# Vision transformer block: patch embedding, causal attention, ternary-weight feed-forward, residuals

A Trainium2 kernel in raw Bass, and a series of changes to it. Each change is traced through the code, then its result is given.

The kernel embeds 592 tokens, normalises them, runs 16 heads as 8 pairs over six groups of at most three images, then applies the output projection and a ternary-weight feed-forward layer. Five engine queues are written by hand in raw blocks, and named semaphores with running counts are the ordering between them. `steps` runs pair 0 with an integer j, pairs 1 to 6 in a `Fori` loop with a register j, and then integers 7 and 8; step j computes scores for pair j and attends for pair j - 1. The eight PSUM banks are reused by phase: B[2:4] hold value products and later transposed probabilities, B[4:6] attended values, B[6:8] transposed tokens and then projections. Most float32 operands, though not those of `scores` and `attend`, are split into high and low float32r parts, so that each of their products is a sum of several matmuls.

## The inputs

The reference program's inputs, by name, type and shape:

~~~text
x: float32 [16, 3, 96, 96]
L0_tok_W: float32 [256, 768]
L0_tok_b: float32 [256]
L0_tok_cls_token: float32 [1, 1, 256]
L0_tok_pos_embed: float32 [1, 37, 256]
L0_attn_W_Q: float32 [16, 64, 256]
L0_attn_W_K: float32 [16, 64, 256]
L0_attn_W_V: float32 [16, 64, 256]
L0_attn_W_O: float32 [16, 256, 64]
L0_attn_b_Q: float32 [16, 64]
L0_attn_b_K: float32 [16, 64]
L0_attn_b_V: float32 [16, 64]
L0_attn_b_O: float32 [256]
L0_ffn_W1: float32 [1024, 256]
L0_ffn_b1: float32 [1024]
L0_ffn_W2: float32 [256, 1024]
L0_ffn_b2: float32 [256]
~~~

## The kernel

This version passes the check below.

~~~python
import concourse.bass as bass
from concourse import mybir
from contextlib import ExitStack
from itertools import zip_longest
F32 = mybir.dt.float32
F32R = mybir.dt.float32r
ALU = mybir.AluOpType
ACT = mybir.ActivationFunctionType
AX = mybir.AxisListType
IMAGES, SEQ, DIM = 16, 37, 256
TOKENS = IMAGES * SEQ
PATCH_DIM = 3 * 16 * 16
KP = PATCH_DIM // 128
KD = DIM // 128
HEADS, HEAD_DIM = 16, 64
PAIRS = HEADS // 2
FF = 1024
FT = FF // 128
TILES = [(t, min(128, TOKENS - t)) for t in range(0, TOKENS, 128)]
NT = len(TILES)
PER_GROUP = 128 // SEQ
GROUP = PER_GROUP * SEQ
GROUPS = [(g, min(GROUP, TOKENS - g)) for g in range(0, TOKENS, GROUP)]
NG = len(GROUPS)
UNITS = 2 * NG
UW = GROUP + 1
HALF = TOKENS // 2
ZHALF = [(0, 3 * GROUP), (3 * GROUP, TOKENS)]
FFN_CHUNKS = [(0, 256, 0, 2), (256, TOKENS, 2, NT)]
PASSES_AT = [(3, 1), (2, 2), (2, 2), (2, 2), (2, 2), (2, 2), (0, 0)]
VALUES_AT = 3
SPLIT_AT = (1, 2)
EARLY = 4
KEYS_AT = (4, 5)
EPS = 1e-5
SCALE = float(HEAD_DIM) ** -0.5
HIDDEN_KEY = -1e5 / SCALE
OTHER_IMAGE = -1e30
def vit_block(nc, xw, wqk, wv, wo, w1, w2, bias_cols, bias_rows, tok_bias, cls, pos, out):
    with ExitStack() as ctx:
        def sb(name, shape, dt=F32):
            return ctx.enter_context(nc.sbuf_tensor(name, shape, dt))
        def overlay(*specs):
            def size(spec):
                n = 1
                for d in spec[1][1:]:
                    n *= d
                return n
            held = max(range(len(specs)), key=lambda i: size(specs[i]))
            tensors = {}
            for i, spec in enumerate(specs):
                if i != held:
                    with nc.sbuf_tensor(*spec) as tensors[i]:
                        pass
            tensors[held] = sb(*specs[held])
            return [tensors[i] for i in range(len(specs))]
        def sem(name):
            return ctx.enter_context(nc.semaphore(name))
        XW = [128, KP, TOKENS + DIM]
        xw_sb, attn = overlay(("xw_sb", XW, F32), ("attn", [128, 3 * UNITS * UW], F32))
        xw_hi, z_hi = overlay(("xw_hi", XW, F32R), ("z_hi", [128, PAIRS * TOKENS], F32R))
        xw_lo, V, h_lo = overlay(("xw_lo", XW, F32R), ("V", [128, NG, FF], F32), ("h_lo", [128, FT, TOKENS], F32R))
        wqk_sb, h_hi = overlay(("wqk_sb", [128, (PAIRS + 1) * KD * 256], F32), ("h_hi", [128, FT, TOKENS], F32R))
        wv_sb = sb("wv_sb", [128, KD, FF])
        wv_split, z_lo = overlay(("wv_split", [128, 2 * KD, FF], F32R), ("z_lo", [128, PAIRS * TOKENS], F32R))
        wv_hi, wv_lo = wv_split[:, 0:KD, :], wv_split[:, KD:2 * KD, :]
        wo_sb = sb("wo_sb", [128, PAIRS * DIM])
        w1_sb, wo_hi = overlay(("w1_sb", [128, KD * FF], F32), ("wo_hi", [128, PAIRS * DIM], F32R))
        w2_sb, wo_lo = overlay(("w2_sb", [128, FT * DIM], F32), ("wo_lo", [128, PAIRS * DIM], F32R))
        cols = sb("cols", [128, 4 * 8])
        rows = sb("rows", [128, 2 * DIM])
        pos_sb, xn = overlay(("pos_sb", [SEQ, DIM], F32), ("xn", [128, NT, DIM], F32))
        first_sb = sb("first_sb", [SEQ, DIM])
        ident = sb("ident", [128, 128])
        first_hi, first_lo = sb("first_hi", [SEQ, DIM], F32R), sb("first_lo", [SEQ, DIM], F32R)
        onehot, pt = overlay(("onehot", [SEQ, TOKENS], F32R), ("pt", [GROUP, 4 * UW], F32))
        mask = sb("mask", [GROUP, UW])
        ones = sb("ones", [128, 128])
        power = sb("power", [128, 1])
        wqk_hi = [sb(f"wqk_hi{n}", [128, KD * 256], F32R) for n in range(2)]
        wqk_lo = [sb(f"wqk_lo{n}", [128, KD * 256], F32R) for n in range(2)]
        w1q, w2q = sb("w1q", [128, KD * FF], F32R), sb("w2q", [128, FT * DIM], F32R)
        below = wv_sb[:, :, :].rearrange("p k n -> p (k n)")
        absum = sb("absum", [128, 2])
        gate = sb("gate", [128, 4])
        h0 = sb("h0", [128, NT, DIM])
        h1 = sb("h1", [128, NT, DIM])
        stat = sb("stat", [128, NT, 6])
        mv = sb("mv", [128, NT, 2])
        ve = sb("ve", [128, NT])
        rs0, rs1 = sb("rs0", [128, NT]), sb("rs1", [128, NT])
        rt0, rt1 = sb("rt0", [128, NT]), sb("rt1", [128, NT])
        XC = GROUP * NG
        xn_hi, xn_lo = sb("xn_hi", [128, KD, XC], F32R), sb("xn_lo", [128, KD, XC], F32R)
        V = V[0:GROUP, :, :]
        Vp = [sb(f"Vp{n}", [GROUP, NG, 128]) for n in range(2)]
        HR = max(b - a for a, b, _, _ in FFN_CHUNKS)
        qk, late = overlay(("qk", [128, 4 * TOKENS], F32), ("late", [128, 2 * HR + NT * DIM], F32))
        QT = [qk[:, n * TOKENS:(n + 1) * TOKENS] for n in (0, 1)]
        KT = [qk[:, n * TOKENS:(n + 1) * TOKENS] for n in (2, 3)]
        hr = [late[:, n * HR:(n + 1) * HR] for n in range(2)]
        y = late[:, 2 * HR:].rearrange("p (i n) -> p i n", n=DIM)
        by_unit = attn[0:GROUP, :].rearrange("p (a u c) -> p a u c", a=3, c=UW)
        P = [by_unit[:, 0], by_unit[:, 1]]
        SM = by_unit[:, 2]
        nmax = sb("nmax", [GROUP, UNITS])
        rsum = sb("rsum", [GROUP, UNITS])
        rinv = sb("rinv", [GROUP, UNITS])
        PT = [pt[:, n * 2 * UW:(n + 1) * 2 * UW].rearrange("p (h q) -> p h q", h=2) for n in range(2)]
        B = [ctx.enter_context(nc.psum_tensor(f"bank{n}", [128, 512], F32)) for n in range(8)]
        S_BANK, T_BANK, Z_BANK, J_BANK = B[0:2], B[2:4], B[4:6], B[6:8]
        XT_BANK = [B[6:8], [B[3], B[5]]]
        O_BANK = [B[6], B[7], B[0], B[1], B[2]]
        U_BANK = [B[4], B[6], B[7]]
        D_BANK = [B[0], B[1], B[2], B[3], B[5]]
        ld_xw = [sem(f"ld_xw{k}") for k in range(KP)]
        ld_small, ld_cols, ld_rows = sem("ld_small"), sem("ld_cols"), sem("ld_rows")
        ld_wqk, ld_wv, ld_wo, ld_w1, ld_w2 = (sem(f"ld_{n}") for n in ("wqk", "wv", "wo", "w1", "w2"))
        filled = sem("filled")
        consts_ready = sem("consts_ready")
        zeros_ready = sem("zeros_ready")
        add_ready = sem("add_ready")
        xwh_done, xw_ready = sem("xwh_done"), sem("xw_ready")
        fh_done, first_ready = sem("fh_done"), sem("first_ready")
        woh_done, wo_ready = sem("woh_done"), sem("wo_ready")
        emb_done = sem("emb_done")
        h_ready = sem("h_ready")
        stat_done, mv_done, ve_ready = sem("stat_done"), sem("mv_done"), sem("ve_ready")
        pow_done, nt_a, rstd_ready = sem("pow_done"), sem("nt_a"), sem("rstd_ready")
        xn_done = sem("xn_done")
        xt_done = sem("xt_done")
        xh_done, xn_ready = sem("xh_done"), sem("xn_ready")
        wvh_done, wv_ready = sem("wvh_done"), sem("wv_ready")
        wqh_done, wq_ready = sem("wqh_done"), sem("wq_ready")
        abs_done, total_done, gam_done, gate_done, gate_ready = (
            sem(n) for n in ("abs_done", "total_done", "gam_done", "gate_done", "gate_ready"))
        below_done, wff_ready = sem("below_done"), sem("wff_ready")
        v_done = sem("v_done")
        va_ready, vd_ready = sem("va_ready"), sem("vd_ready")
        vp_ready = sem("vp_ready")
        proj_done = sem("proj_done")
        q_ready, k_ready = sem("q_ready"), sem("k_ready")
        s_done, sm_ready, exp_done = sem("s_done"), sem("sm_ready"), sem("exp_done")
        inv_ready, p_ready = sem("inv_ready"), sem("p_ready")
        t_done = sem("t_done")
        pt_ready = [sem("pt_even_ready"), sem("pt_odd_ready")]
        z_done, z_ready = [sem("z0_done"), sem("z1_done")], [sem("z0_ready"), sem("z1_ready")]
        zh_done = [sem("zh0_done"), sem("zh1_done")]
        hb0_ready, hb1_ready = sem("hb0_ready"), sem("hb1_ready")
        o_done = sem("o_done")
        f1_done, relu_done, hh_done, ff_ready = sem("f1_done"), sem("relu_done"), sem("hh_done"), sem("ff_ready")
        f2_done, y_ready, stored = sem("f2_done"), sem("y_ready"), sem("stored")
        block = ctx.enter_context(nc.Block())
        def cols_of(group_units, j):
            return cols[:, bass.ds(group_units * 8 + j, 1)]
        def steps(eng, step):
            step(0, 0)
            with eng.Fori(0, PAIRS // 2 - 1) as twice:
                step(twice * 2 + 1, 1)
                step(twice * 2 + 2, 0)
            step(PAIRS - 1, 1)
            step(PAIRS, 0)
        def count(eng, value):
            if not isinstance(value, int):
                eng.lower_val(value)
            return value
        def has(j, lo, hi):
            return lo <= j < hi if isinstance(j, int) else True
        @block.sync
        def _(sp):
            for k in range(KP):
                sp.dma_start(xw_sb[:, k, :], xw[k]).then_inc(ld_xw[k], 16)
            sp.dma_start(pos_sb[:, :], pos).then_inc(ld_small, 16)
            sp.dma_start(first_sb[0:1, :], cls).then_inc(ld_small, 16)
            sp.dma_start(first_sb[1:SEQ, :], tok_bias.broadcast_to([SEQ - 1, DIM])).then_inc(ld_small, 16)
            sp.dma_start(wv_sb[:, :, :], wv).then_inc(ld_wv, 16)
            sp.dma_start(cols[:, :], bias_cols).then_inc(ld_cols, 16)
            sp.dma_start(rows[:, :], bias_rows.broadcast_to([128, 2 * DIM])).then_inc(ld_rows, 16)
            sp.dma_start(w1_sb[:, :], w1).then_inc(ld_w1, 16)
            sp.dma_start(w2_sb[:, :], w2).then_inc(ld_w2, 16)
            sp.dma_start(wqk_sb[:, 0:PAIRS * KD * 256], wqk).then_inc(ld_wqk, 16)
            sp.dma_start(wo_sb[:, :], wo).then_inc(ld_wo, 16)
            def step(j, par):
                if has(j, 0, PAIRS):
                    read, copied = count(sp, j), count(sp, 16 * j)
                    sp.wait_ge(va_ready, NG)
                    if has(j, 1, PAIRS):
                        sp.wait_ge(z_ready[1], read)
                        sp.wait_ge(vp_ready, copied)
                    else:
                        sp.wait_ge(vd_ready, NG)
                    sp.dma_start(Vp[par][:, :, :], V[:, :, bass.ds(j * 128, 128)]).then_inc(vp_ready, 16)
            steps(sp, step)
            for i, (t, n) in enumerate(TILES):
                sp.wait_ge(y_ready, i + 1)
                sp.dma_start(out[t:t + n, :], y[0:n, i, :]).then_inc(stored, 16)
            sp.wait_ge(stored, 16 * NT)
        @block.gpsimd
        def _(pool):
            pool.memset(onehot[:, :].bitcast(F32), 0.0).then_inc(filled, 1)
            pool.memset(ident[:, :], 0.0).then_inc(filled, 1)
            pool.memset(mask[:, :], 0.0).then_inc(filled, 1)
            pool.memset(power[:, :], -0.5).then_inc(filled, 1)
            pool.wait_ge(filled, 4)
            pool.affine_select(out=onehot[:, :], in_=onehot[:, :].bitcast(F32), compare_op=ALU.not_equal, fill=1.0, base=0,
                               pattern=[[0, IMAGES], [-1, SEQ]], channel_multiplier=1).then_inc(consts_ready, 1)
            pool.affine_select(out=ident[:, :], in_=ident[:, :], compare_op=ALU.not_equal, fill=1.0, base=0,
                               pattern=[[-1, 128]], channel_multiplier=1).then_inc(consts_ready, 1)
            mk = mask[:, 0:GROUP]
            pool.affine_select(out=mk, in_=mk, compare_op=ALU.is_ge, fill=HIDDEN_KEY, base=0,
                               pattern=[[-1, GROUP]], channel_multiplier=1).then_inc(filled, 1)
            pool.wait_ge(filled, 5)
            pool.affine_select(out=mk, in_=mk, compare_op=ALU.is_ge, fill=OTHER_IMAGE, base=0,
                               pattern=[[-SEQ, PER_GROUP], [0, SEQ]], channel_multiplier=1).then_inc(filled, 1)
            pool.wait_ge(filled, 6)
            pool.affine_select(out=mk, in_=mk, compare_op=ALU.is_ge, fill=OTHER_IMAGE, base=SEQ - 1,
                               pattern=[[SEQ, PER_GROUP], [0, SEQ]], channel_multiplier=-1).then_inc(consts_ready, 1)
            def inverse_root(i, rs):
                pool.wait_ge(ve_ready, i + 1)
                t = i % NT
                n = TILES[t][1]
                pool.tensor_tensor(rs[0:n, t:t + 1], ve[0:n, t:t + 1], power[0:n, :], ALU.pow).then_inc(pow_done, 1)
            for i in range(NT):
                inverse_root(i, rs0)
            pool.wait_ge(ld_rows, 16)
            for i, (t, n) in enumerate(TILES):
                pool.wait_ge(h_ready, i + 1)
                pool.wait_ge(xn_done, i + 1)
                pool.tensor_tensor(h0[0:n, i, :], h0[0:n, i, :], rows[0:n, 0:DIM], ALU.add).then_inc(hb0_ready, 1)
            pool.wait_ge(wff_ready, 2)
            pool.wait_ge(woh_done, 1)
            pool.tensor_tensor(wo_lo[:, :], wo_sb[:, :], wo_hi[:, :].bitcast(F32),
                               ALU.subtract).then_inc(wo_ready, 1)
            def step(j, par):
                if has(j, 0, PAIRS):
                    for half, units, n in ((0, slice(0, 6), GROUP), (1, slice(6, 10), GROUP), (1, slice(10, 12), SEQ)):
                        pool.wait_ge(inv_ready, 2 * j + half + 1)
                        pool.wait_ge(exp_done, 12 * j + units.stop)
                        p = P[par][0:n, units, 0:n]
                        pool.tensor_tensor(p, p, rinv[0:n, units].unsqueeze(2).broadcast_to(list(p.shape)),
                                           ALU.mult).then_inc(p_ready, 1)
            steps(pool, step)
            for i, (t, n) in enumerate(TILES):
                inverse_root(NT + i, rs1)
            for i, (t, n) in enumerate(TILES):
                pool.wait_ge(h_ready, NT + i + 1)
                pool.wait_ge(xn_done, NT + i + 1)
                pool.tensor_tensor(h1[0:n, i, :], h1[0:n, i, :], rows[0:n, DIM:2 * DIM], ALU.add).then_inc(hb1_ready, 1)
        def transposed_hi(act, i):
            t, n = TILES[i % NT]
            act.wait_ge(xt_done, i + 1)
            bank = XT_BANK[i // NT][i % 2]
            act.activation(xn_hi[:, :, t:t + n], bank[:, 0:2 * 128].rearrange("p (k t) -> p k t", k=2)[:, :, 0:n],
                           ACT.Copy, scale=-0.5).then_inc(xh_done, 1)
        def relus(act, c, f0, f1):
            t0, t1, _, _ = FFN_CHUNKS[c]
            for f in range(f0, f1):
                act.wait_ge(f1_done, c * FT + f + 1)
                if c * FT + f >= 2:
                    act.wait_ge(ff_ready, c * FT + f - 1)
                act.activation(hr[f % 2][:, 0:t1 - t0], U_BANK[(c * FT + f) % 3][:, 0:t1 - t0], ACT.Relu,
                               bias=cols[:, 24 + f:25 + f]).then_inc(relu_done, 1)
        @block.scalar
        def _(act):
            for k in range(KP):
                act.wait_ge(ld_xw[k], 16)
                act.activation(xw_hi[:, k, :], xw_sb[:, k, :], ACT.Copy).then_inc(xwh_done, 1)
            act.wait_ge(ld_wv, 16)
            for k in range(KD):
                act.activation(wv_hi[:, k, :], wv_sb[:, k, :], ACT.Copy).then_inc(wvh_done, 1)
            for i, (t, n) in enumerate(TILES):
                act.wait_ge(stat_done, i + 1)
                act.activation(h0[0:n, i, :], B[i][0:n, 0:DIM], ACT.Copy).then_inc(h_ready, 1)
                if i >= 2:
                    transposed_hi(act, i - 2)
            for m in range(2):
                act.wait_ge((ld_w1, ld_w2)[m], 16)
                if m:
                    act.wait_ge(abs_done, m)
                else:
                    act.wait_ge(wv_ready, KD)
                act.activation(below, (w1_sb, w2_sb)[m][:, :], ACT.Abs,
                               accum_out=absum[:, m:m + 1]).then_inc(abs_done, 1)
            def values_a(g):
                act.wait_ge(v_done, 2 * g + 1)
                act.activation(V[:, g, 0:512], B[(2 * g) % 4][0:GROUP, :], ACT.Copy).then_inc(va_ready, 1)
            for g in range(NG - 1):
                if g < 2:
                    transposed_hi(act, NT - 2 + g)
                values_a(g)
            def queries(j, par, c):
                n = count(act, 4 * j + c + 1)
                act.wait_ge(ld_cols, 16)
                act.wait_ge(proj_done, n)
                act.activation(QT[par][:, c * HALF:(c + 1) * HALF], J_BANK[c][:, 0:HALF], ACT.Identity,
                               bias=cols_of(0, j)).then_inc(q_ready, 1)
            queries(0, 0, 0)
            queries(0, 0, 1)
            act.wait_ge(wff_ready, 1)
            act.wait_ge(ld_wo, 16)
            act.activation(wo_hi[:, :], wo_sb[:, :], ACT.Copy).then_inc(woh_done, 1)
            def attended_hi(j, half):
                a, b = ZHALF[half]
                n = count(act, j + 1)
                act.wait_ge(ld_cols, 16)
                act.wait_ge(z_done[half], n)
                act.activation(z_hi[:, bass.ds(j * TOKENS + a, b - a)], Z_BANK[half][:, 0:b - a], ACT.Identity,
                               bias=cols_of(2, j)).then_inc(zh_done[half], 1)
            def step(j, par):
                for g, (t, n) in enumerate(GROUPS):
                    if has(j, 1, PAIRS + 1) and g % 2:
                        act.wait_ge(t_done, 6 * (j - 1) + g + 1)
                        act.activation(PT[1][0:n, :, 0:n],
                                       T_BANK[1][0:n, 0:2 * UW].rearrange("p (h q) -> p h q", h=2)[:, :, 0:n],
                                       ACT.Copy).then_inc(pt_ready[1], 1)
                    if g == 1 and has(j, 0, PAIRS - 1):
                        queries(j + 1, 1 - par, 0)
                    if has(j, 0, PAIRS):
                        for h in range(2):
                            u = 2 * g + h
                            act.wait_ge(sm_ready, 12 * j + u + 1)
                            act.activation(P[par][0:n, u, 0:n], SM[0:n, u, 0:n], ACT.Exp, bias=nmax[0:n, u:u + 1],
                                           scale=-1.0, accum_out=rsum[0:n, u:u + 1]).then_inc(exp_done, 1)
                    if isinstance(j, int) and j == 0 and g == VALUES_AT:
                        values_a(NG - 1)
                    if g == 2 and has(j, 0, PAIRS - 1):
                        queries(j + 1, 1 - par, 1)
                if has(j, 1, PAIRS + 1):
                    attended_hi(j - 1, 0)
                    attended_hi(j - 1, 1)
            steps(act, step)
            for i in range(NT - 2):
                transposed_hi(act, NT + i)
            relus(act, 0, 0, FT // 2)
            transposed_hi(act, 2 * NT - 2)
            relus(act, 0, FT // 2, FT)
            transposed_hi(act, 2 * NT - 1)
            relus(act, 1, 0, FT)
        def hidden(dve, c, f0, f1):
            t0, t1, _, _ = FFN_CHUNKS[c]
            for f in range(f0, f1):
                n = c * FT + f + 1
                r = hr[f % 2][:, 0:t1 - t0]
                dve.wait_ge(relu_done, n)
                dve.tensor_copy(h_hi[:, f, t0:t1], r).then_inc(hh_done, 1)
                dve.wait_ge(hh_done, n)
                dve.tensor_tensor(h_lo[:, f, t0:t1], r, h_hi[:, f, t0:t1].bitcast(F32),
                                  ALU.subtract).then_inc(ff_ready, 1)
        @block.vector
        def _(dve):
            dve.memset(ones[:, :], 1.0).then_inc(zeros_ready, 1)
            dve.memset(wqk_sb[:, PAIRS * KD * 256:], 0.0).then_inc(zeros_ready, 1)
            for k in range(KD):
                dve.memset(xn_hi[:, k, TOKENS:].bitcast(F32), 0.0).then_inc(zeros_ready, 1)
                dve.memset(xn_lo[:, k, TOKENS:].bitcast(F32), 0.0).then_inc(zeros_ready, 1)
            dve.memset(rsum[:, :], 1.0).then_inc(zeros_ready, 1)
            for n, free in enumerate((*pt_ready, *z_ready)):
                dve.memset(rinv[:, n:n + 1], 1.0).then_inc(free, 1)
            for k in range(KP):
                dve.wait_ge(xwh_done, k + 1)
                dve.tensor_tensor(xw_lo[:, k, :], xw_sb[:, k, :], xw_hi[:, k, :].bitcast(F32),
                                  ALU.subtract).then_inc(xw_ready, 1)
            dve.wait_ge(ld_small, 48)
            dve.tensor_tensor(first_sb[:, :], first_sb[:, :], pos_sb[:, :], ALU.add).then_inc(add_ready, 1)
            dve.wait_ge(add_ready, 1)
            dve.tensor_copy(first_hi[:, :], first_sb[:, :]).then_inc(fh_done, 1)
            dve.wait_ge(fh_done, 1)
            dve.tensor_tensor(first_lo[:, :], first_sb[:, :], first_hi[:, :].bitcast(F32),
                              ALU.subtract).then_inc(first_ready, 1)
            for k in range(KD):
                dve.wait_ge(wvh_done, k + 1)
                dve.tensor_tensor(wv_lo[:, k, :], wv_sb[:, k, :], wv_hi[:, k, :].bitcast(F32),
                                  ALU.subtract).then_inc(wv_ready, 1)
            def variance(i, src):
                t = i % NT
                n = TILES[t][1]
                dve.wait_ge(emb_done if i < NT else h_ready, i + 1)
                dve.bn_stats(stat[0:n, t, :], src).then_inc(stat_done, 1)
                yield
                dve.wait_ge(stat_done, i + 1)
                dve.bn_aggr(mv[0:n, t, :], stat[0:n, t, :]).then_inc(mv_done, 1)
                yield
                dve.wait_ge(mv_done, i + 1)
                dve.tensor_scalar(ve[0:n, t:t + 1], mv[0:n, t, 1:2], EPS, None, ALU.add).then_inc(ve_ready, 1)
                yield
            def normalise(i, h, rs, rt):
                t = i % NT
                n = TILES[t][1]
                r, w, v = rs[0:n, t:t + 1], rt[0:n, t:t + 1], ve[0:n, t:t + 1]
                dve.wait_ge(pow_done, i + 1)
                dve.scalar_tensor_tensor(w, r, r, v, ALU.mult, ALU.mult).then_inc(nt_a, 1)
                yield
                dve.wait_ge(nt_a, i + 1)
                dve.scalar_tensor_tensor(w, w, -3.0, r, ALU.add, ALU.mult).then_inc(rstd_ready, 1)
                yield
                dve.wait_ge(rstd_ready, i + 1)
                if i < NT:
                    dve.wait_ge(h_ready, i + 1)
                else:
                    dve.wait_ge(xt_done, i - NT + 1)
                dve.tensor_scalar(xn[0:n, t, :], h[0:n, t, :], mv[0:n, t, 0:1], w,
                                  ALU.subtract, ALU.mult).then_inc(xn_done, 1)
                yield
            def together(*chains):
                for parts in zip_longest(*chains):
                    pass
            def transposed_lo(i):
                t, n = TILES[i % NT]
                dve.wait_ge(xh_done, i + 1)
                src = XT_BANK[i // NT][i % 2][:, 0:2 * 128].rearrange("p (k t) -> p k t", k=2)[:, :, 0:n]
                dve.scalar_tensor_tensor(xn_lo[:, :, t:t + n], src, -0.5, xn_hi[:, :, t:t + n].bitcast(F32),
                                         ALU.mult, ALU.subtract).then_inc(xn_ready, 1)
            def split_pair(j, par):
                src = wqk_sb[:, bass.ds(j * (KD * 256), KD * 256)]
                dve.tensor_copy(wqk_hi[par][:, :], src).then_inc(wqh_done, 1)
                yield
                dve.wait_ge(wqh_done, j + 1)
                dve.tensor_tensor(wqk_lo[par][:, :], src, wqk_hi[par][:, :].bitcast(F32),
                                  ALU.subtract).then_inc(wq_ready, 1)
                yield
            for i in range(NT + 1):
                together(*([variance(i, B[i][0:TILES[i][1], 0:DIM])] if i < NT else []),
                         *([normalise(i - 1, h0, rs0, rt0)] if i else []))
                if 2 <= i < NT:
                    transposed_lo(i - 2)
            def ternary(m):
                src, dst = ((w1_sb, w1q), (w2_sb, w2q))[m]
                if m == 0:
                    dve.wait_ge(abs_done, 2)
                else:
                    dve.wait_ge(wff_ready, 1)
                dve.tensor_scalar(below, src[:, :], gate[:, 2 + m:3 + m], None, ALU.is_lt).then_inc(below_done, 1)
                dve.wait_ge(below_done, m + 1)
                dve.scalar_tensor_tensor(dst[:, :], src[:, :], gate[:, m:m + 1], below,
                                         ALU.is_gt, ALU.subtract).then_inc(wff_ready, 1)
            def values_b(g):
                dve.wait_ge(v_done, 2 * g + 2)
                dve.tensor_copy(V[:, g, 512:1024], B[(2 * g + 1) % 4][0:GROUP, :]).then_inc(vd_ready, 1)
            for g in range(NG - 1):
                if g < 2:
                    transposed_lo(NT - 2 + g)
                values_b(g)
                if g == 0:
                    dve.wait_ge(ld_wqk, 16)
                    together(split_pair(0, 0), split_pair(1, 1))
                if g == 1:
                    dve.wait_ge(total_done, 1)
                    dve.tensor_scalar(gate[:, 0:2], Z_BANK[0][:, 0:2], 1.0 / (DIM * FF), EPS,
                                      ALU.mult, ALU.add).then_inc(gam_done, 1)
                    dve.wait_ge(gam_done, 1)
                    dve.tensor_scalar(gate[:, 2:4], gate[:, 0:2], -0.5, None, ALU.mult).then_inc(gate_done, 1)
                    dve.wait_ge(gate_done, 1)
                    dve.tensor_scalar(gate[:, 0:2], gate[:, 0:2], 0.5, None, ALU.mult).then_inc(gate_ready, 1)
                    dve.wait_ge(gate_ready, 1)
                if g in (1, 2):
                    ternary(g - 1)
            def keys(j, par, c):
                dve.wait_ge(proj_done, 4 * j + c + 3)
                if isinstance(j, int) and j == 0 and c == 0:
                    dve.wait_ge(ld_cols, 16)
                dve.tensor_scalar(KT[par][:, c * HALF:(c + 1) * HALF], J_BANK[c][:, 0:HALF],
                                  cols_of(1, j), None, ALU.add).then_inc(k_ready, 1)
            keys(0, 0, 0)
            keys(0, 0, 1)
            def inverse_sums(j, half):
                u = slice(6 * half, 6 * half + 6)
                dve.wait_ge(exp_done, 12 * j + 6 * half + 6)
                if has(j, 1, PAIRS):
                    dve.wait_ge(p_ready, 3 * j - 2 + 2 * half)
                dve.reciprocal(rinv[:, u], rsum[:, u]).then_inc(inv_ready, 1)
            def masked_scores(j, g):
                t, n = GROUPS[g]
                for h in range(2):
                    u = 2 * g + h
                    if has(j, 1, PAIRS):
                        dve.wait_ge(exp_done, 12 * (j - 1) + u + 1)
                    n_done = count(dve, 12 * j + u + 1)
                    dve.wait_ge(consts_ready, 3)
                    dve.wait_ge(s_done, n_done)
                    dve.tensor_tensor_reduce(
                        out=SM[0:n, u, 0:n], in0=S_BANK[h][0:n, 0:n], in1=mask[0:n, 0:n], scale=-SCALE,
                        scalar=1e38, op0=ALU.add, op1=ALU.min, accum_out=nmax[0:n, u:u + 1],
                    ).then_inc(sm_ready, 1)
            def even_transposed(j, g):
                n = GROUPS[g][1]
                dve.wait_ge(t_done, 6 * j + g + 1)
                dve.tensor_copy(PT[0][0:n, :, 0:n],
                                T_BANK[0][0:n, 0:2 * UW].rearrange("p (h q) -> p h q", h=2)[:, :, 0:n]
                                ).then_inc(pt_ready[0], 1)
            def step(j, par):
                split = iter(())
                for g in range(NG):
                    if g in (2, 4) and has(j, 1, PAIRS + 1):
                        even_transposed(j - 1, g)
                    if has(j, 0, PAIRS):
                        masked_scores(j, g)
                    if g == SPLIT_AT[0] and has(j, 0, PAIRS - 1):
                        dve.wait_ge(proj_done, 4 * (j + 1))
                        if has(j, 0, PAIRS - 2):
                            split = split_pair(j + 2, par)
                    if g in SPLIT_AT:
                        next(split, None)
                    if g in KEYS_AT and has(j, 0, PAIRS - 1):
                        keys(j + 1, 1 - par, KEYS_AT.index(g))
                    if g == 3 and has(j, 0, PAIRS):
                        inverse_sums(j, 0)
                    if g == VALUES_AT and isinstance(j, int) and j == 0:
                        values_b(NG - 1)
                if has(j, 0, PAIRS):
                    inverse_sums(j, 1)
                if has(j, 1, PAIRS + 1):
                    attended_lo(j - 1, 0)
                if has(j, 0, PAIRS):
                    even_transposed(j, 0)
                if has(j, 1, PAIRS + 1):
                    attended_lo(j - 1, 1)
            def attended_lo(j, half):
                a, b = ZHALF[half]
                at = bass.ds(j * TOKENS + a, b - a)
                n = count(dve, j + 1)
                dve.wait_ge(ld_cols, 16)
                dve.wait_ge(zh_done[half], n)
                dve.scalar_tensor_tensor(z_lo[:, at], Z_BANK[half][:, 0:b - a], cols_of(2, j), z_hi[:, at].bitcast(F32),
                                         ALU.add, ALU.subtract).then_inc(z_ready[half], 1)
            steps(dve, step)
            def residual(i):
                t, n = TILES[i]
                dve.wait_ge(o_done, i + 1)
                dve.wait_ge(hb0_ready, i + 1)
                dve.tensor_tensor(h1[0:n, i, :], O_BANK[i][0:n, 0:DIM], h0[0:n, i, :], ALU.add).then_inc(h_ready, 1)
            for i in range(NT):
                residual(i)
                together(variance(NT + i, h1[0:TILES[i][1], i, :]))
                if i >= 2:
                    transposed_lo(NT + i - 2)
                together(normalise(NT + i, h1, rs1, rt1))
            hidden(dve, 0, 0, FT // 2)
            transposed_lo(2 * NT - 2)
            hidden(dve, 0, FT // 2, FT)
            transposed_lo(2 * NT - 1)
            hidden(dve, 1, 0, FT)
            for i, (t, n) in enumerate(TILES):
                dve.wait_ge(f2_done, i + 1)
                dve.wait_ge(hb1_ready, i + 1)
                dve.tensor_tensor(y[0:n, i, :], D_BANK[i][0:n, 0:DIM], h1[0:n, i, :], ALU.add).then_inc(y_ready, 1)
        @block.tensor
        def _(pe):
            mm = nc.tensor.matmul
            def finish(passes):
                for _ in passes:
                    pass
            def embed(i, k):
                t, n = TILES[i]
                for m, (a, b) in enumerate(((xw_hi, xw_hi), (xw_hi, xw_lo), (xw_lo, xw_hi))):
                    mm(B[i][0:n, 0:DIM], a[:, k, t:t + n], b[:, k, TOKENS:], start=(k == 0 and m == 0), stop=False)
            def transposes(i):
                t, n = TILES[i % NT]
                pe.wait_ge(xn_done, i + 1)
                if i % NT >= 2:
                    pe.wait_ge(xn_ready, i - 1)
                bank = XT_BANK[i // NT][i % 2]
                for k in range(KD):
                    last = nc.tensor.transpose(bank[:, k * 128:k * 128 + n], xn[0:n, i % NT, k * 128:k * 128 + 128],
                                               ident[0:n, 0:n])
                last.then_inc(xt_done, 1)
            def values(g):
                for half in range(2):
                    if 2 * g + half >= 4:
                        pe.wait_ge((va_ready, vd_ready)[half], g - 1)
                    c = slice(half * 512, half * 512 + 512)
                    terms = [(k, a, b) for k in range(KD) for a, b in ((xn_hi, wv_hi), (xn_hi, wv_lo), (xn_lo, wv_hi))]
                    for m, (k, a, b) in enumerate(terms):
                        last = mm(B[(2 * g + half) % 4][0:GROUP, :], a[:, k, g * GROUP:(g + 1) * GROUP], b[:, k, c],
                                  start=(m == 0), stop=(m == len(terms) - 1))
                        if m == len(terms) - 1:
                            last.then_inc(v_done, 1)
                        yield
            for k in range(EARLY):
                pe.wait_ge(xw_ready, k + 1)
                for i in range(NT):
                    embed(i, k)
            for i, (t, n) in enumerate(TILES):
                for k in range(EARLY, KP):
                    if i == 0:
                        pe.wait_ge(xw_ready, k + 1)
                    embed(i, k)
                if i == 0:
                    pe.wait_ge(first_ready, 1)
                    pe.wait_ge(consts_ready, 2)
                mm(B[i][0:n, 0:DIM], onehot[:, t:t + n], first_hi[:, :], start=False, stop=False)
                mm(B[i][0:n, 0:DIM], onehot[:, t:t + n], first_lo[:, :], start=False, stop=True).then_inc(emb_done, 1)
                if i >= 2:
                    transposes(i - 2)
            pe.wait_ge(zeros_ready, 7)
            pe.wait_ge(wv_ready, KD)
            pe.wait_ge(h_ready, NT)
            for g in range(NG - 1):
                pe.wait_ge(xn_ready, min(NT, g + 1))
                finish(values(g))
                if g < 2:
                    transposes(NT - 2 + g)
                if g == 1:
                    pe.wait_ge(abs_done, 2)
                    mm(Z_BANK[0][:, 0:2], ones[:, :], absum[:, :], start=True, stop=True).then_inc(total_done, 1)
            def projection(j, par):
                for c in range(4):
                    what, half = c // 2, c % 2
                    if c == 0:
                        pe.wait_ge(wq_ready, j + 1)
                    if what:
                        pe.wait_ge(q_ready, 2 * j + half + 1)
                    elif has(j, 1, PAIRS):
                        pe.wait_ge(k_ready, 2 * j + half - 1)
                    tok = slice(half * HALF, (half + 1) * HALF)
                    terms = [(k, a, b) for k in range(KD) for a, b in
                             ((wqk_hi[par], xn_hi), (wqk_hi[par], xn_lo), (wqk_lo[par], xn_hi))]
                    for m, (k, a, b) in enumerate(terms):
                        w = slice(k * 256 + what * 128, k * 256 + what * 128 + 128)
                        last = mm(J_BANK[half][:, 0:HALF], a[:, w], b[:, k, tok],
                                  start=(m == 0), stop=(m == len(terms) - 1))
                        if m == len(terms) - 1:
                            last.then_inc(proj_done, 1)
                        yield
            finish(projection(0, 0))
            def scores(j, par, g):
                t, n = GROUPS[g]
                if g == 0:
                    pe.wait_ge(q_ready, 2 * j + 2)
                    pe.wait_ge(k_ready, 2 * j + 2)
                for h in range(2):
                    if g >= 1 or has(j, 1, PAIRS):
                        read = count(pe, 12 * j + 2 * g + h - 1)
                        if g == NG - 1:
                            pe.wait_ge(ld_cols, 16)
                        pe.wait_ge(sm_ready, read)
                    elif h == 0:
                        pe.wait_ge(va_ready, NG - 1)
                        pe.wait_ge(vd_ready, NG - 1)
                    d = slice(64 * h, 64 * h + 64)
                    mm(S_BANK[h][0:n, 0:n], QT[par][d, t:t + n], KT[par][d, t:t + n],
                       start=True, stop=True).then_inc(s_done, 1)
            def probs_transposed(j, par, g):
                t, n = GROUPS[g]
                divided = count(pe, 3 * j + (1, 1, 1, 2, 2, 3)[g])
                read = count(pe, 3 * j + g // 2 + 1)
                pe.wait_ge(consts_ready, 2)
                if g in (0, 3, 5):
                    pe.wait_ge(p_ready, divided)
                if g >= 2 or has(j, 1, PAIRS):
                    pe.wait_ge(pt_ready[g % 2], read)
                for h in range(2):
                    last = nc.tensor.transpose(T_BANK[g % 2][0:n, h * UW:h * UW + n], P[par][0:n, 2 * g + h, 0:n],
                                               ident[0:n, 0:n])
                last.then_inc(t_done, 1)
            def attend(j, par, g):
                t, n = GROUPS[g]
                half, at = g // 3, t - ZHALF[g // 3][0]
                if g == 0:
                    pe.wait_ge(vp_ready, 16 * (j + 1))
                if g % 3 == 0 and has(j, 1, PAIRS):
                    pe.wait_ge(z_ready[half], j + 1)
                here = count(pe, 3 * j + g // 2 + 2)
                if g == NG - 1:
                    pe.wait_ge(ld_cols, 16)
                pe.wait_ge(pt_ready[g % 2], here)
                for h in range(2):
                    last = mm(Z_BANK[half][64 * h:64 * h + 64, at:at + n], Vp[par][0:n, g, 64 * h:64 * h + 64],
                              PT[g % 2][0:n, h, 0:n], start=True, stop=True)
                if g % 3 == 2:
                    last.then_inc(z_done[half], 1)
            def output(i, pairs):
                t, n = TILES[i]
                for j in pairs:
                    if j == 0:
                        pe.wait_ge(wo_ready, 1)
                        if i == 0:
                            pe.wait_ge(k_ready, 2 * PAIRS)
                        if i == 2:
                            pe.wait_ge(sm_ready, UNITS * PAIRS)
                        if i == 4:
                            pe.wait_ge(pt_ready[0], 3 * PAIRS + 1)
                    pe.wait_ge(z_ready[0], j + 2)
                    if t + n > ZHALF[0][1]:
                        pe.wait_ge(z_ready[1], j + 2)
                    tok, w = slice(j * TOKENS + t, j * TOKENS + t + n), slice(j * DIM, (j + 1) * DIM)
                    for m, (a, b) in enumerate(((z_hi, wo_hi), (z_hi, wo_lo), (z_lo, wo_hi))):
                        last = mm(O_BANK[i][0:n, 0:DIM], a[:, tok], b[:, w],
                                  start=(j == 0 and m == 0), stop=(j == PAIRS - 1 and m == 2))
                        if j == PAIRS - 1 and m == 2:
                            last.then_inc(o_done, 1)
                        yield
            def step(j, par):
                last_values = values(NG - 1) if isinstance(j, int) and j == 0 else iter(())
                if has(j, 0, PAIRS - 1):
                    passes = projection(j + 1, 1 - par)
                elif j == PAIRS - 1:
                    passes = (p for i in range(2) for p in output(i, range(PAIRS - 3)))
                else:
                    passes = (p for i, pairs in ((0, range(PAIRS - 3, PAIRS - 1)), (1, range(PAIRS - 3, PAIRS - 1)),
                                                 (2, range(PAIRS - 1))) for p in output(i, pairs))
                for g in range(NG + 1):
                    for _ in range(PASSES_AT[g][0]):
                        next(passes, None)
                    if g < NG and has(j, 1, PAIRS + 1):
                        probs_transposed(j - 1, 1 - par, g)
                    if not has(j, 0, PAIRS):
                        for _ in range(3):
                            next(passes, None)
                    if g >= 1 and has(j, 1, PAIRS + 1):
                        attend(j - 1, 1 - par, g - 1)
                    if g < NG and has(j, 0, PAIRS):
                        scores(j, par, g)
                    for _ in range(4):
                        next(last_values, None)
                    for _ in range(PASSES_AT[g][1]):
                        next(passes, None)
                if not has(j, 0, PAIRS - 1):
                    finish(passes)
                if isinstance(j, int) and j == 0:
                    pe.wait_ge(va_ready, NG)
                    pe.wait_ge(vd_ready, NG)
                    pe.wait_ge(gam_done, 1)
            steps(pe, step)
            def up(c, f):
                t0, t1, _, i1 = FFN_CHUNKS[c]
                n = c * FT + f
                if f == 0:
                    pe.wait_ge(xn_ready, NT + i1)
                if n >= 3:
                    pe.wait_ge(relu_done, n - 2)
                terms = [(k, b) for k in range(KD) for b in (xn_hi, xn_lo)]
                for m, (k, b) in enumerate(terms):
                    last = mm(U_BANK[n % 3][:, 0:t1 - t0], w1q[:, k * FF + f * 128:k * FF + f * 128 + 128], b[:, k, t0:t1],
                              start=(m == 0), stop=(m == len(terms) - 1))
                last.then_inc(f1_done, 1)
            def down(i):
                t, n = TILES[i]
                pe.wait_ge(ff_ready, FT if i < FFN_CHUNKS[0][3] else 2 * FT)
                if i < 3:
                    pe.wait_ge(h_ready, NT + 3 + i)
                for f in range(FT):
                    for m, a in enumerate((h_hi, h_lo)):
                        last = mm(D_BANK[i][0:n, 0:DIM], a[:, f, t:t + n], w2q[:, f * DIM:(f + 1) * DIM],
                                  start=(f == 0 and m == 0), stop=(f == FT - 1 and m == 1))
                        if f == FT - 1 and m == 1:
                            last.then_inc(f2_done, 1)
                        yield
            finish(output(0, range(PAIRS - 1, PAIRS)))
            finish(output(1, range(PAIRS - 1, PAIRS)))
            finish(output(2, range(PAIRS - 1, PAIRS)))
            pe.wait_ge(pt_ready[1], 3 * PAIRS + 1)
            transposes(NT)
            finish(output(3, range(PAIRS)))
            transposes(NT + 1)
            finish(output(4, range(PAIRS)))
            transposes(NT + 2)
            pe.wait_ge(wff_ready, 2)
            for f in range(FT):
                up(0, f)
                if f % 4 == 3:
                    transposes(NT + 3 + f // 4)
            downs = (p for i in range(FFN_CHUNKS[0][3]) for p in down(i))
            for f in range(FT):
                up(1, f)
                for _ in range(7 if f >= 3 else 0):
                    next(downs, None)
            finish(downs)
            for i in range(FFN_CHUNKS[0][3], NT):
                finish(down(i))
def kernel(**inputs):
    import numpy as np
    import concourse.bacc as bacc
    from concourse.bass_utils import run_bass_kernel_spmd
    def two(a, width):
        return np.ascontiguousarray(a.reshape(-1, 128, width).transpose(1, 0, 2))
    g = {k: np.asarray(v) for k, v in inputs.items()}
    p = g["x"].reshape(IMAGES, 3, 6, 16, 6, 16).transpose(0, 2, 4, 1, 3, 5).reshape(IMAGES, SEQ - 1, PATCH_DIM)
    tok = np.zeros((IMAGES, SEQ, PATCH_DIM), p.dtype)
    tok[:, 1:] = p
    xt = tok.reshape(TOKENS, PATCH_DIM).T.reshape(KP, 128, TOKENS)
    wt = g["L0_tok_W"].T.reshape(KP, 128, DIM)
    wq, wk, wvt = (g[f"L0_attn_W_{n}"].reshape(HEADS * HEAD_DIM, DIM).T for n in "QKV")
    wqk = np.stack([a.reshape(KD, 128, PAIRS, 128) for a in (wq, wk)], 3)
    arrays = {
        "xw": np.ascontiguousarray(np.concatenate([xt, wt], 2)),
        "wqk": np.ascontiguousarray(wqk.transpose(1, 2, 0, 3, 4)).reshape(128, PAIRS * KD * 256),
        "wv": two(wvt, FF),
        "wo": two(g["L0_attn_W_O"].transpose(0, 2, 1).reshape(HEADS * HEAD_DIM, DIM), DIM).reshape(128, PAIRS * DIM),
        "w1": two(g["L0_ffn_W1"].T, FF).reshape(128, KD * FF),
        "w2": two(g["L0_ffn_W2"].T, DIM).reshape(128, FT * DIM),
        "bias_cols": np.ascontiguousarray(np.concatenate(
            [g[n].reshape(8, 128).T for n in ("L0_attn_b_Q", "L0_attn_b_K", "L0_attn_b_V", "L0_ffn_b1")], 1)),
        "bias_rows": np.concatenate([g["L0_attn_b_O"], g["L0_ffn_b2"]]).reshape(1, 2 * DIM),
        "tok_bias": g["L0_tok_b"].reshape(1, DIM),
        "cls": g["L0_tok_cls_token"].reshape(1, DIM),
        "pos": np.ascontiguousarray(g["L0_tok_pos_embed"].reshape(SEQ, DIM)),
    }
    nc = bacc.Bacc("TRN2", target_bir_lowering=False, num_devices=1)
    args = [nc.dram_tensor(f"in_{n}", a.shape, mybir.dt.from_np(a.dtype), kind="ExternalInput").ap()
            for n, a in arrays.items()]
    out = nc.dram_tensor("out", (TOKENS, DIM), F32, kind="ExternalOutput").ap()
    vit_block(nc, *args, out)
    r = run_bass_kernel_spmd(nc, [{f"in_{n}": a for n, a in arrays.items()}], core_ids=[0])
    return r.results[0]["out"].reshape(IMAGES, SEQ, DIM)
~~~

## The check

Each version is built for the chip and then run in the instruction-level simulator with its race detector on. The run must end, and the outputs must be finite and agree with the reference within bounds. A version can fail by a data race (a PSUM bank conflict among them), a semaphore race, a deadlock, NaN or inf, wrong values, a read of memory that it has not written, or a refusal by the build. The simulator fills memory that was never written with NaN and refuses most reads of bytes that still belong to an earlier tile.

## Change 1, to the kernel above

~~~diff
--- before.py
+++ after.py
@@ -27,11 +27,11 @@
 HALF = TOKENS // 2
 ZHALF = [(0, 3 * GROUP), (3 * GROUP, TOKENS)]
 FFN_CHUNKS = [(0, 256, 0, 2), (256, TOKENS, 2, NT)]
-PASSES_AT = [(3, 1), (2, 2), (2, 2), (2, 2), (2, 2), (2, 2), (0, 0)]
+PASSES_AT = [(3, 2), (2, 2), (2, 2), (2, 2), (2, 2), (1, 2), (0, 0)]
 VALUES_AT = 3
 SPLIT_AT = (1, 2)
 EARLY = 4
-KEYS_AT = (4, 5)
+QUERIES_AT, KEYS_AT = (1, 3), (4, 5)
 EPS = 1e-5
 SCALE = float(HEAD_DIM) ** -0.5
 HIDDEN_KEY = -1e5 / SCALE
@@ -180,17 +180,6 @@
             sp.dma_start(w2_sb[:, :], w2).then_inc(ld_w2, 16)
             sp.dma_start(wqk_sb[:, 0:PAIRS * KD * 256], wqk).then_inc(ld_wqk, 16)
             sp.dma_start(wo_sb[:, :], wo).then_inc(ld_wo, 16)
-            def step(j, par):
-                if has(j, 0, PAIRS):
-                    read, copied = count(sp, j), count(sp, 16 * j)
-                    sp.wait_ge(va_ready, NG)
-                    if has(j, 1, PAIRS):
-                        sp.wait_ge(z_ready[1], read)
-                        sp.wait_ge(vp_ready, copied)
-                    else:
-                        sp.wait_ge(vd_ready, NG)
-                    sp.dma_start(Vp[par][:, :, :], V[:, :, bass.ds(j * 128, 128)]).then_inc(vp_ready, 16)
-            steps(sp, step)
             for i, (t, n) in enumerate(TILES):
                 sp.wait_ge(y_ready, i + 1)
                 sp.dma_start(out[t:t + n, :], y[0:n, i, :]).then_inc(stored, 16)
@@ -233,6 +222,12 @@
                                ALU.subtract).then_inc(wo_ready, 1)
             def step(j, par):
                 if has(j, 0, PAIRS):
+                    if isinstance(j, int) and j == 0:
+                        pool.wait_ge(va_ready, NG)
+                        pool.wait_ge(vd_ready, NG)
+                    if has(j, 2, PAIRS):
+                        pool.wait_ge(z_ready[1], j)
+                    pool.tensor_copy(Vp[par][:, :, :], V[:, :, bass.ds(j * 128, 128)]).then_inc(vp_ready, 1)
                     for half, units, n in ((0, slice(0, 6), GROUP), (1, slice(6, 10), GROUP), (1, slice(10, 12), SEQ)):
                         pool.wait_ge(inv_ready, 2 * j + half + 1)
                         pool.wait_ge(exp_done, 12 * j + units.stop)
@@ -313,8 +308,8 @@
                         act.activation(PT[1][0:n, :, 0:n],
                                        T_BANK[1][0:n, 0:2 * UW].rearrange("p (h q) -> p h q", h=2)[:, :, 0:n],
                                        ACT.Copy).then_inc(pt_ready[1], 1)
-                    if g == 1 and has(j, 0, PAIRS - 1):
-                        queries(j + 1, 1 - par, 0)
+                    if g in QUERIES_AT and has(j, 0, PAIRS - 1):
+                        queries(j + 1, 1 - par, QUERIES_AT.index(g))
                     if has(j, 0, PAIRS):
                         for h in range(2):
                             u = 2 * g + h
@@ -323,10 +318,9 @@
                                            scale=-1.0, accum_out=rsum[0:n, u:u + 1]).then_inc(exp_done, 1)
                     if isinstance(j, int) and j == 0 and g == VALUES_AT:
                         values_a(NG - 1)
-                    if g == 2 and has(j, 0, PAIRS - 1):
-                        queries(j + 1, 1 - par, 1)
+                    if g == 4 and has(j, 1, PAIRS + 1):
+                        attended_hi(j - 1, 0)
                 if has(j, 1, PAIRS + 1):
-                    attended_hi(j - 1, 0)
                     attended_hi(j - 1, 1)
             steps(act, step)
             for i in range(NT - 2):
@@ -502,15 +496,14 @@
                         next(split, None)
                     if g in KEYS_AT and has(j, 0, PAIRS - 1):
                         keys(j + 1, 1 - par, KEYS_AT.index(g))
+                    if g == 4 and has(j, 1, PAIRS + 1):
+                        attended_lo(j - 1, 0)
                     if g == 3 and has(j, 0, PAIRS):
                         inverse_sums(j, 0)
                     if g == VALUES_AT and isinstance(j, int) and j == 0:
                         values_b(NG - 1)
                 if has(j, 0, PAIRS):
                     inverse_sums(j, 1)
-                if has(j, 1, PAIRS + 1):
-                    attended_lo(j - 1, 0)
-                if has(j, 0, PAIRS):
                     even_transposed(j, 0)
                 if has(j, 1, PAIRS + 1):
                     attended_lo(j - 1, 1)
@@ -611,6 +604,8 @@
                         pe.wait_ge(q_ready, 2 * j + half + 1)
                     elif has(j, 1, PAIRS):
                         pe.wait_ge(k_ready, 2 * j + half - 1)
+                    elif half == 0:
+                        pe.wait_ge(gam_done, 1)
                     tok = slice(half * HALF, (half + 1) * HALF)
                     terms = [(k, a, b) for k in range(KD) for a, b in
                              ((wqk_hi[par], xn_hi), (wqk_hi[par], xn_lo), (wqk_lo[par], xn_hi))]
@@ -656,7 +651,9 @@
                 t, n = GROUPS[g]
                 half, at = g // 3, t - ZHALF[g // 3][0]
                 if g == 0:
-                    pe.wait_ge(vp_ready, 16 * (j + 1))
+                    pe.wait_ge(vp_ready, j + 1)
+                if g == 0 and isinstance(j, int) and j == 0:
+                    pe.wait_ge(gam_done, 1)
                 if g % 3 == 0 and has(j, 1, PAIRS):
                     pe.wait_ge(z_ready[half], j + 1)
                 here = count(pe, 3 * j + g // 2 + 2)
@@ -715,11 +712,8 @@
                     for _ in range(PASSES_AT[g][1]):
                         next(passes, None)
                 if not has(j, 0, PAIRS - 1):
-                    finish(passes)
-                if isinstance(j, int) and j == 0:
-                    pe.wait_ge(va_ready, NG)
-                    pe.wait_ge(vd_ready, NG)
-                    pe.wait_ge(gam_done, 1)
+                    for _ in passes:
+                        pass
             steps(pe, step)
             def up(c, f):
                 t0, t1, _, i1 = FFN_CHUNKS[c]
~~~

The per-pair copy of V into Vp moves from a sync-queue DMA to a GpSimd tensor_copy, the projection, query and attended steps are retimed, and the tensor queue's waits closing step 0 are replaced. Two things are to be checked: whether the first probs_transposed writes T_BANK only after values_a(NG - 1) and values_b(NG - 1) have read it, and whether each copy overwrites Vp[par] only after its last attend has finished.

`values(NG - 1)` writes B[2] and B[3], since (2 * 5) % 4 is 2, and T_BANK is B[2:4]. Its readers raise the sixth va_ready and the sixth vd_ready. The first `probs_transposed`, in step 1, passes `pe.wait_ge(p_ready, divided)` with a count of 1. GpSimd's multiply by `rinv` raises p_ready, and in step 0 `pool.wait_ge(va_ready, NG)` and `pool.wait_ge(vd_ready, NG)` stand ahead of it. A p_ready of 1 therefore carries both reads. Both are reached: the 12 matmuls of values(5) are spread four each over groups 0 to 2 of step 0.

The copy for pair j reuses the buffer of pair j - 2. `pool.wait_ge(z_ready[1], j)` counts one increment from the `rinv` memset and one per `attended_lo` of half 1, so it needs pairs 0 to j - 2. That chain runs back through zh_done[1] to z_done[1], raised by the last matmul of group 5. The Trainium skill, page "TensorE: Matmul & The Clock Gate", states that matmuls end in program order, so every read of Vp[par] is over.

Verdict: it passes the check.

Result: the version passed the check.

## Change 2, on top of change 1

~~~diff
--- before.py
+++ after.py
@@ -604,8 +604,6 @@
                         pe.wait_ge(q_ready, 2 * j + half + 1)
                     elif has(j, 1, PAIRS):
                         pe.wait_ge(k_ready, 2 * j + half - 1)
-                    elif half == 0:
-                        pe.wait_ge(gam_done, 1)
                     tok = slice(half * HALF, (half + 1) * HALF)
                     terms = [(k, a, b) for k in range(KD) for a, b in
                              ((wqk_hi[par], xn_hi), (wqk_hi[par], xn_lo), (wqk_lo[par], xn_hi))]
~~~

The tensor queue's wait on gam_done at the start of projection(0, 0) is removed. Two things are to be checked: whether the first attend writes Z_BANK[0] only after the DVE read that raises gam_done, and whether projection(0, 0) writes J_BANK only after transposed_hi and transposed_lo have read the transposes held in those banks.

The DVE read of Z_BANK[0] raises gam_done, and `dve.wait_ge(gam_done, 1)` follows it in the DVE stream, ahead of `keys(0, 0, 0)` and `keys(0, 0, 1)`. Those two raise k_ready to 2. In step 0 `scores` at group 0 holds `pe.wait_ge(k_ready, 2 * j + 2)`, a count of 2. The first attend is issued in step 1, later on the same tensor queue, so its write into Z_BANK[0] comes after the read. The gam_done wait inside `attend` is not needed for this; it is not emitted there, because pair 0's j is a register expression.

J_BANK is B[6:8], the banks of `XT_BANK[0]`, which held the transposes of tiles 0 to 4. `transposed_lo(i)` waits for xh_done at i + 1, so it follows `transposed_hi(i)`, and it raises xn_ready. The values loop holds `pe.wait_ge(xn_ready, min(NT, g + 1))`, which at g = 4 is 5. All five tiles have then been read by both engines, and `projection(0, 0)` stands behind that loop on the tensor queue.

Verdict: it passes the check.

Result: the version passed the check.

## Change 3, on top of change 2

~~~diff
--- before.py
+++ after.py
@@ -439,7 +439,7 @@
                     together(split_pair(0, 0), split_pair(1, 1))
                 if g == 1:
                     dve.wait_ge(total_done, 1)
-                    dve.tensor_scalar(gate[:, 0:2], Z_BANK[0][:, 0:2], 1.0 / (DIM * FF), EPS,
+                    dve.tensor_scalar(gate[:, 0:2], J_BANK[0][:, 0:2], 1.0 / (DIM * FF), EPS,
                                       ALU.mult, ALU.add).then_inc(gam_done, 1)
                     dve.wait_ge(gam_done, 1)
                     dve.tensor_scalar(gate[:, 2:4], gate[:, 0:2], -0.5, None, ALU.mult).then_inc(gate_done, 1)
~~~

The DVE instruction that computes gate[:, 0:2] now takes its input from J_BANK[0] instead of Z_BANK[0]. Two things are to be checked: whether J_BANK[0][:, 0:2] holds the sums of absum when total_done is raised, and whether projection(0, 0) writes J_BANK[0] only after this read.

The matmul of `ones` with `absum` writes `Z_BANK[0][:, 0:2]`, which is B[4], and raises total_done. J_BANK[0] is B[6]. In the same iteration, g = 1, the tensor queue runs `transposes(NT - 2 + g)` just before it, which is tile 4 with `XT_BANK[0][0]`, also B[6]. So B[6][:, 0:2] holds the normalised values of tokens 512 and 513, one dimension per partition, scaled by -2.

`projection(0, 0)` stands behind `values(4)`, whose second half waits for vd_ready at 3. The third increment is `values_b(2)`, traced after `dve.wait_ge(gam_done, 1)`, so the projection writes B[6] only after this read. The bytes read are written and stable, but they are not the sums.

A normalised value over 256 dimensions is at most 16 in size, so after the -2 and the division by DIM * FF = 262144 it is below 1.3e-4, with either sign and different on each partition. `gate` thus carries no mean of |w1| or |w2|. `ternary` cuts both weight matrices at these thresholds, and the feed-forward output is wrong.

Verdict: it gives wrong values.

Result: the version gave wrong values.

~~~text
output 0 (16, 37, 256): relative error 8.592e-01 (under 2e-2 is asked for); farthest at (11, 11, 222): -1512.43115234375 for -371.60626220703125
~~~

## Change 4, on top of change 2

~~~diff
--- before.py
+++ after.py
@@ -180,6 +180,16 @@
             sp.dma_start(w2_sb[:, :], w2).then_inc(ld_w2, 16)
             sp.dma_start(wqk_sb[:, 0:PAIRS * KD * 256], wqk).then_inc(ld_wqk, 16)
             sp.dma_start(wo_sb[:, :], wo).then_inc(ld_wo, 16)
+            def step(j, par):
+                if has(j, 0, PAIRS):
+                    if isinstance(j, int) and j == 0:
+                        sp.wait_ge(va_ready, NG)
+                        sp.wait_ge(vd_ready, NG)
+                    else:
+                        sp.wait_ge(z_ready[1], j)
+                        sp.wait_ge(vp_ready, 16 * j)
+                    sp.dma_start(Vp[par][:, :, :], V[:, :, bass.ds(j * 128, 128)]).then_inc(vp_ready, 16)
+            steps(sp, step)
             for i, (t, n) in enumerate(TILES):
                 sp.wait_ge(y_ready, i + 1)
                 sp.dma_start(out[t:t + n, :], y[0:n, i, :]).then_inc(stored, 16)
@@ -222,12 +232,6 @@
                                ALU.subtract).then_inc(wo_ready, 1)
             def step(j, par):
                 if has(j, 0, PAIRS):
-                    if isinstance(j, int) and j == 0:
-                        pool.wait_ge(va_ready, NG)
-                        pool.wait_ge(vd_ready, NG)
-                    if has(j, 2, PAIRS):
-                        pool.wait_ge(z_ready[1], j)
-                    pool.tensor_copy(Vp[par][:, :, :], V[:, :, bass.ds(j * 128, 128)]).then_inc(vp_ready, 1)
                     for half, units, n in ((0, slice(0, 6), GROUP), (1, slice(6, 10), GROUP), (1, slice(10, 12), SEQ)):
                         pool.wait_ge(inv_ready, 2 * j + half + 1)
                         pool.wait_ge(exp_done, 12 * j + units.stop)
@@ -649,7 +653,7 @@
                 t, n = GROUPS[g]
                 half, at = g // 3, t - ZHALF[g // 3][0]
                 if g == 0:
-                    pe.wait_ge(vp_ready, j + 1)
+                    pe.wait_ge(vp_ready, 16 * (j + 1))
                 if g == 0 and isinstance(j, int) and j == 0:
                     pe.wait_ge(gam_done, 1)
                 if g % 3 == 0 and has(j, 1, PAIRS):
@@ -710,8 +714,11 @@
                     for _ in range(PASSES_AT[g][1]):
                         next(passes, None)
                 if not has(j, 0, PAIRS - 1):
-                    for _ in passes:
-                        pass
+                    finish(passes)
+                if isinstance(j, int) and j == 0:
+                    pe.wait_ge(va_ready, NG)
+                    pe.wait_ge(vd_ready, NG)
+                    pe.wait_ge(gam_done, 1)
             steps(pe, step)
             def up(c, f):
                 t0, t1, _, i1 = FFN_CHUNKS[c]
~~~

The per-pair copy of V into Vp returns from GpSimd to a sync-queue DMA counted by 16, and the tensor queue again ends step 0 with waits on va_ready, vd_ready and gam_done. Two things are to be checked: whether the waits on z_ready[1] and vp_ready keep each DMA off a Vp buffer still being read, and whether every wait closing step 0 can be satisfied without later tensor-queue work.

The DMA for pair j writes Vp[j % 2], last read by pair j - 2. z_ready[1] starts at 1 from the `rinv` memset and gains one per `attended_lo` of half 1, so `sp.wait_ge(z_ready[1], j)` needs pair j - 2, whose chain goes back through zh_done[1] to z_done[1] after group 5. `sp.wait_ge(vp_ready, 16 * j)` keeps one DMA in flight. The Trainium skill, page "DMA: Bandwidth & Descriptors", states that only the full 16 means landed and that two DMAs sharing a semaphore can fill each other's count; here `16 * (j + 1)` can come only from DMA j.

The closing waits need six va_ready, six vd_ready and one gam_done. The 12 matmuls of values(5) are issued four each in groups 0 to 2 of step 0. `values_a(5)` and `values_b(5)` stand at group 3 of ACT and DVE, behind `scores` of groups 0 to 3 and projection matmuls 1 to 12, all issued in step 0. gam_done follows total_done, raised before `projection(0, 0)`. These waits then hold step 1's first writes of T_BANK and Z_BANK[0] behind the reads.

Verdict: it passes the check.

Result: the version passed the check.

## Change 5, on top of change 2

~~~diff
--- before.py
+++ after.py
@@ -594,7 +594,7 @@
                     transposes(NT - 2 + g)
                 if g == 1:
                     pe.wait_ge(abs_done, 2)
-                    mm(Z_BANK[0][:, 0:2], ones[:, :], absum[:, :], start=True, stop=True).then_inc(total_done, 1)
+                    mm(J_BANK[0][:, 0:2], ones[:, :], absum[:, :], start=True, stop=True).then_inc(total_done, 1)
             def projection(j, par):
                 for c in range(4):
                     what, half = c // 2, c % 2
~~~

The matmul of ones with absum now writes J_BANK[0][:, 0:2] instead of Z_BANK[0][:, 0:2]. Two things are to be checked: whether J_BANK[0] holds no transposes that transposed_hi or transposed_lo has yet to read when the matmul writes it, and whether the instruction that computes gate[:, 0:2] reads the bank holding the sums.

J_BANK[0] is B[6]. At g = 1 the tensor queue runs `transposes(4)` into `XT_BANK[0][0]`, which is B[6], and then the matmul, with only `pe.wait_ge(abs_done, 2)` between. ACT raises that count before its values loop, while `transposed_hi(4)` stands inside it at g = 1. So nothing orders that read against the matmul's write of columns 0 and 1. This place is at fault, and its effect turns on timing.

The DVE instruction still reads `Z_BANK[0][:, 0:2]`, which is B[4], on all 128 partitions. Until then B[4] has been written by `embed(4, k)` and the two `onehot` matmuls of tile 4, all to `B[i][0:n, 0:DIM]`. 592 tokens leave 592 - 512 = 80 for tile 4, so n is 80. The matmul that filled all 128 partitions of columns 0 and 1 now goes elsewhere.

Partitions 80 to 127 of B[4] therefore hold nothing at the read, and partitions 0 to 79 hold an embedding. However the B[6] pair falls, the `gate` instruction reads 48 partitions that were never written.

Verdict: it reads memory that it has not written, or goes out of bounds.

Result: the version read memory that it had not written, or went out of bounds.

~~~text
RuntimeError: Attempt to read data for psum tensor bank4 (id: 5) accessed memory that's partially uninitialized
~~~
